# A change to a kernel

A Trainium2 kernel in raw Bass. Each change is traced through the code before it is run; then its result is given, and at the end why.

## The inputs

From the reference program:

~~~python
kernel_name = 'mk_perceiver_d1_seqx_r8_b6b185'
~~~

The reference program's inputs, by name, type and shape:

~~~text
x: float32 [16, 32, 512]
ctx_4096: float32 [16, 512, 512]
L0_xattn_W_lin1: float32 [64, 256]
L0_xattn_b_lin1: float32 [64]
L0_xattn_W_lin2: float32 [64, 256]
L0_xattn_b_lin2: float32 [64]
L0_xattn_W_conv1: float32 [32, 64]
L0_xattn_W_conv2: float32 [64, 64]
L0_xattn_W_conv3: float32 [32, 128]
L0_attn_norm_w: float32 [512]
L0_attn_in_proj_w: float32 [18560, 512]
L0_attn_conv_w: float32 [10240, 4]
L0_attn_conv_b: float32 [10240]
L0_attn_dt_bias: float32 [128]
L0_attn_A_log: float32 [128]
L0_attn_Dp: float32 [128]
L0_attn_gnorm_w: float32 [8192]
L0_attn_out_proj_w: float32 [512, 8192]
L0_ffn_w1q: float32 [1376, 128]
L0_ffn_a1: float32 [2, 512]
L0_ffn_b1: float32 [1376, 2]
L0_ffn_w3q: float32 [1376, 128]
L0_ffn_a3: float32 [2, 512]
L0_ffn_b3: float32 [1376, 2]
L0_ffn_w2q: float32 [512, 344]
L0_ffn_a2: float32 [2, 1376]
L0_ffn_b2: float32 [512, 2]
~~~

## The kernel

This version passes the check below. Parts that the changes do not touch are left out, as marked.

~~~python
from contextlib import ExitStack
import concourse.bass as bass
from concourse import mybir
F32 = mybir.dt.float32
F16 = mybir.dt.float16
BF16 = mybir.dt.bfloat16
I32 = mybir.dt.int32
ALU = mybir.AluOpType
ACT = mybir.ActivationFunctionType
X = mybir.AxisListType.X
B, S, D = 16, 32, 512
N = D
C = S
NT = N // 128
M = 4
K = 10
HALF = K // 2
BITS = 10
LEAD = HALF
PTS = 3
SUBS = 15
# ... lines 22 to 30 stand in the diff
EXT = (LEAD + 1) * K + N + HALF - 1
EPS = 1e-5
SLOPE = 0.2
HEADS, HD, GR, NST, TAPS = 128, 64, 8, 128, 4
INNER = HEADS * HD
TOK = B * S
TT = TOK // 128
DT = D // 128
# ... lines 39 to 69 left out
    def link(ins):
        count[0] += 1
        ins.then_inc(sem, 1)
        eng.wait_ge(sem, count[0])
        return ins
    return link
def norm_and_keys(nc, io, scratch, mv_key, st_key, keys_in, weights, latn, fixed):
    with ExitStack() as ctx:
        def sb(name, shape, dt=F32):
            return ctx.enter_context(nc.sbuf_tensor(name, shape, dt))
        used = []
        def sem(name):
            used.append(ctx.enter_context(nc.semaphore(name)))
            return used[-1]
# ... lines 84 to 96 left out
        P64 = B * N // 128
# ... lines 98 to 103 left out
        kp = sb("kp", [128, 4, P64], I32)
        pi = sb("pi", [128, 3, 4, P64], I32)
        pf = sb("pf", [128, 3, 4, P64])
        p16 = sb("p16", [128, 4, 4, P64], F16)
        ident = sb("ident_w", [128, 128])
        lin = sb("lin", [64, 2, 256])
# ... lines 110 to 116 stand in the diff
        inv = sb("inv", [128, 2])
        pw = ctx.enter_context(nc.psum_tensor("pw", [128, 2, 4, 512], F32))
        lat_in = sem("lat_in")
        co_in = sem("co_in")
        idx_in = sem("idx_in")
        fixed_in = sem("fixed_in")
        q_out = sem("q_out")
        q_in = sem("q_in")
# ... lines 125 to 133 left out
        scaled = sem("scaled")
# ... lines 135 to 145 left out
        def _(sp):
# ... lines 147 to 152 left out
            sp.dma_start(fixed["ident"][:, :], io["ident"][0:32, 0:32]).then_inc(fixed_in, 16)
            sp.wait_ge(q_ready, 1)
            sp.dma_start(scratch["q"], ci[:, :]).then_inc(q_out, 16)
            sp.wait_ge(q_out, 16)
            sp.dma_start(qin[:, :, :], scratch["q"].rearrange("(k b) n -> k (b n)", k=3)
                         .rearrange("k (p i) -> p k i", p=128)).then_inc(q_in, 16)
            sp.wait_ge(latn_ready, 1)
            sp.dma_start(scratch["f0"].rearrange("(t p) d -> p t d", p=128), latn[:, :, :]).then_inc(stored, 16)
# ... lines 161 to 170 left out
        def _(pe):
            pe.wait_ge(w_in, 16 * 7)
            for l in range(2):
                for m in range(M):
                    nc.tensor.matmul(pw[:, l, 0, 0:C], convT[:, l, :],
                                     lin[:, l, 0:128].rearrange("p (c m) -> p m c", m=M)[:, m, :],
                                     start=m == 0, stop=m == M - 1)
                nc.tensor.matmul(pw[:, l, 0, C:C + 128], convT[:, l, :], lin[:, l, 128:256], start=True, stop=True)
                nc.tensor.matmul(pw[:, l, 1, 0:1], convT[:, l, :], blin[:, l:l + 1], start=True, stop=True)\
                    .then_inc(folded, 1)
            for l, W in enumerate(weights):
                O = W["O"]
                pe.wait_ge(scaled, l + 1)
# ... lines 184 to 190 stand in the diff
            for l in range(2):
                act.dma_start(lin[:, l, :], io["lin" + str(l + 1)]).then_inc(w_in, 16)
                act.dma_start(convT[:, l, :], io["convT" + str(l + 1)]).then_inc(w_in, 16)
                act.dma_start(blin[:, l:l + 1], io["blin" + str(l + 1)]).then_inc(w_in, 16)
            act.dma_start(ident[:, :], io["ident"]).then_inc(w_in, 16)
            for m in range(M):
# ... lines 197 to 205 left out
        def _(dve):
# ... lines 207 to 248 left out
            dve.wait_ge(q_in, 16)
# ... lines 250 to 292 left out
            for part, row, unit in ((0, 0, 32.0), (1, 2, 1.0 / 32.0), (2, 1, 1.0)):
                v.tensor_scalar(p16[:, :, row, :], pf[:, part, :, :], unit, None, ALU.mult).then_inc(keys_ready, 1)
            link(v.memset(eff[:, :, :, :].rearrange("p l c m -> p l (c m)"), 0.0))
            for l, W in enumerate(weights):
                dve.wait_ge(folded, l + 1)
                link(v.tensor_copy(W["bias"][:, :], pw[:, l, 1, 0:1]))
                link(v.tensor_reduce(W["amax"][:, :], pw[:, l, 0, 0:C + 128], X, ALU.max, apply_absolute_value=True))
                link(v.tensor_scalar(W["amax"][:, :], W["amax"][:, :], 1e-30, None, ALU.max))
                link(v.reciprocal(inv[:, l:l + 1], W["amax"][:, :]))
                link(v.tensor_scalar(both[:, l, :], pw[:, l, 0, 0:C], inv[:, l:l + 1], None, ALU.mult))
                link(v.tensor_copy(coarse[:, l, :], both[:, l, :]))
# ... lines 304 to 312 stand in the diff
                link(v.tensor_copy(W["center"][:, 0:O], pw[:, l, 2, 0:O]))
                stack = W["stack"][:, :, :].rearrange("p h o -> p (h o)")
                v.tensor_copy(stack[0:96, :], pw[0:96, l, 3, 0:4 * O]).then_inc(stacked, 1)
                link(v.tensor_copy(coarse_n[96:128, l, 0:4 * O], pw[96:128, l, 3, 0:4 * O]))
                link(v.tensor_tensor(stack[96:128, :], pw[96:128, l, 3, 0:4 * O], coarse_n[96:128, l, 0:4 * O],
                                     ALU.subtract))
            dve.wait_ge(stacked, 2)
def ranks(nc, io, scratch, rank, mv_key, st_key, keys_in):
    with ExitStack() as ctx:
        def sb(name, shape, dt=F32):
            return ctx.enter_context(nc.sbuf_tensor(name, shape, dt))
        used = []
        def sem(name):
            used.append(ctx.enter_context(nc.semaphore(name)))
            return used[-1]
        sign = sb("sign", [128, 4, N], F16)
        less = sb("less", [128, 4, N], F16)
# ... lines 330 to 335 left out
        scaled = sem("scaled_r")
# ... lines 337 to 357 left out
        def _(dve):
            v = nc.vector
            with dve.Fori(0, B) as b:
                for t in range(NT):
                    for m in (1, 3):
                        dve.wait_ge(compared, b * (M * NT) + (t * M + m + 1))
                        dve.wait_ge(counted, b * (2 * NT) + (2 * t + m // 2 + 1))
                        v.tensor_scalar(less[:, (2 * t + m // 2) % 4, :], diff[:, t % 2, m, :], 0.0, 0.0, ALU.is_lt,
                                        ALU.add, accum_out=rank[:, bass.ds(b + m * B, 1), t]).then_inc(counted, 1)
            dve.wait_ge(signed, B * 2 * NT + 4)
            v.tensor_scalar(rank[:, :, :].rearrange("p (a c) t -> p a c t", a=2)[:, :, 0:B, :], tally[:, :, :, :],
                            -0.5, (N - 1) / 2.0, ALU.mult, ALU.add).then_inc(scaled, 1)
        @block.scalar
        def _(act):
            with act.Fori(0, B) as b:
                for t in range(NT):
                    for m in (0, 2):
                        act.wait_ge(compared, b * (M * NT) + (t * M + m + 1))
                        act.wait_ge(signed, b * (2 * NT) + (2 * t + m // 2 + 1))
                        nc.scalar.activation(sign[:, (2 * t + m // 2) % 4, :], diff[:, t % 2, m, :], ACT.Sign,
                                             accum_out=tally[:, m // 2, bass.ds(b, 1), t]).then_inc(signed, 1)
# ... lines 379 to 392 left out
def gather_windows(nc, io, scratch, layer, O, feats, runs, perm, rank, fixed):
    with ExitStack() as ctx:
        def sb(name, shape, dt=F32):
            return ctx.enter_context(nc.sbuf_tensor(name + layer, shape, dt))
        used = []
        def sem(name):
            used.append(ctx.enter_context(nc.semaphore(name + "_gw" + layer)))
            return used[-1]
        H2 = EXT // 2
        ident, rep, place = (fixed[name] for name in ("ident", "rep", "place"))
        fb = sb("fb", [32, 2, N])
        t16 = sb("t16", [128, 2, NT * C], F16)
        l16 = sb("l16", [128, 2, NT * C], F16)
        onehot = sb("onehot", [128, 2, M * NT, EXT], F16)
        apart = sb("apart", [128, 3, EXT], F16)
        minus_rank = sb("minus_rank", [128, M * B, NT])
        unit = sb("unit_g", [128, 1])
        ext = sb("ext", [128, 4, EXT])
# ... lines 411 to 417 stand in the diff
        zeroed = sem("zeroed")
        f_in = [sem("f_in0"), sem("f_in1")]
        f_used = sem("f_used")
        tokens_out = sem("tokens_out")
        t16_ready = sem("t16_ready")
# ... lines 423 to 430 left out
        q_v = sem("q_v")
        q_out = [sem(f"q_out{k}") for k in range(4)]
        QV = PTS + 2
        HOT = 10
        LATE = M * NT - HOT
# ... lines 436 to 442 stand in the diff
            one = tile[:, k, at:at + 1]
            return bass.AP(one.tensor, one.offset, [one.ap[0]] + [list(d) for d in dims])
        def first(b):
            return isinstance(b, int) and b == 0
        def late(b):
            return isinstance(b, int) and b >= B - 2
        def store_centre(eng, k, r, m):
            c16 = scratch["c16"].rearrange("(m c) (a g s x) -> m s c a g x", m=2, s=SL, g=GROUPS, x=GP)
            a = bass.ds(r * (4 // SL) + k // SL, 1)
            eng.dma_start(c16[m, k % SL][:, a, :, :].rearrange("c a g x -> c (a g) x"),
                          cen16[m * C:(m + 1) * C, k, :].rearrange("c (g x) -> c g x", x=GP)).then_inc(q_out[k], 16)
        def store_windows(eng, k, r, m):
            q16 = scratch["q16"].rearrange("(a g s) (c m) x -> m s c a g x", m=M, g=GROUPS, s=SL)
            a = bass.ds(r * (4 // SL) + k // SL, 1)
            eng.dma_start(q16[m, k % SL][:, a, :, :].rearrange("c a g x -> c (a g) x"),
                          QT[m * C:(m + 1) * C, k, :, :, :, :].rearrange("c g n j u -> c g (n j u)"))\
                .then_inc(q_out[k], 16)
        @block.sync
        def _(sp):
            def step(k, at):
# ... lines 463 to 473 left out
                if at(3):
                    (b, r), k3 = at(3), (k - 3) % 4
                    sp.wait_ge(q_v, b * QV + 5 * QV)
                    for m in range(M // 2 if late(b) else M):
                        store_windows(sp, k3, r, m)
            steps(sp, step, B, 4)
            for k in range(4):
                sp.wait_ge(q_out[k], QO * (B // 4) + QO)
        @block.gpsimd
        def _(pool):
# ... lines 484 to 490 stand in the diff
        @block.vector
        def _(dve):
            v = nc.vector
            v.memset(unit[:, :], 1.0).then_inc(rank_turned, 1)
            v.tensor_scalar(minus_rank[:, :, :], rank[:, :, :], -1.0, None, ALU.mult).then_inc(rank_turned, 1)
            dve.sem_inc(l16_ready, 2)
            dve.sem_inc(q_v, 4 * QV)
            def step(k, at):
                if at(0):
                    (b, _), h = at(0), k % 2
                    dve.wait_ge(gathered, b + 1)
                    if not first(b):
                        dve.wait_ge(t16_ready, b + 1)
                        v.tensor_tensor(l16[:, h, :], ptok[:, h, 0:NT * C], t16[:, h, :],
                                        ALU.subtract).then_inc(l16_ready, 1)
                    for mt in range(HOT):
                        if first(b) and mt == HOT // 2:
                            dve.wait_ge(t16_ready, b + 1)
                            v.tensor_tensor(l16[:, h, :], ptok[:, h, 0:NT * C], t16[:, h, :],
                                            ALU.subtract).then_inc(l16_ready, 1)
                        v.tensor_scalar(onehot[:, h, mt, :], place[:, :],
                                        rank[:, bass.ds(b + perm[mt // NT] * B, 1), mt % NT], None,
                                        ALU.is_equal).then_inc(hot_ready, 1)
                if at(1):
                    (b, i), k = at(1), (k - 1) % 4
                    dve.wait_ge(zeroed, ZEROS)
                    dve.wait_ge(ext_ready, b + 3)
                    dve.wait_ge(cen_ready, b + 3)
# ... lines 519 to 525 stand in the diff
                    v.tensor_tensor(QT[:, k, LAST, :, :, 0:REST],
                                    rows(ext, k, ahead + GP * LAST, (1, PTS), (1, K), (PTS, REST)),
                                    rows(cen, k, GP * LAST, (1, PTS), (0, K), (PTS, REST)),
                                    ALU.subtract).then_inc(q_v, 1)
                    dve.wait_ge(q_v, b * QV + 5 * QV - 1)
                    v.tensor_tensor(QT[:, k, 0, :, :, 0:2], rows(ext, k, 0, (K, PTS), (1, K), (PTS * K, 2)),
                                    rows(cen, k, 0, (1, PTS), (0, K), (PTS, 2)), ALU.subtract).then_inc(q_v, 1)
            steps(dve, step, B, 4)
# ... lines 534 to 566 left out
        def _(act):
            act.sem_inc(cen_ready, 2)
            act.sem_inc(ext_ready, 2)
            act.wait_ge(zeroed, ZEROS)
# ... lines 571 to 576 left out
            def hots(b, h, j0, j1):
                if j0 == 0:
                    distance(b, 0)
                for j in range(j0, j1):
# ... lines 581 to 584 left out
                    nc.scalar.activation(onehot[:, h, HOT + j, :], apart[:, j % 3, :], ACT.Relu, scale=-1.0,
                                         bias=unit[:, :]).then_inc(late_hot, 1)
            def step(k, at):
                if at(0):
# ... lines 589 to 594 left out
                    nc.scalar.activation(t16[:, h, :], ptok[:, h, 0:NT * C], ACT.Copy).then_inc(t16_ready, 1)
# ... lines 596 to 598 left out
                if at(1):
# ... lines 600 to 602 left out
                    nc.scalar.activation(ext[:, k1, :].rearrange("p (e x) -> p e x", e=2), pext[:, k1 % 2, :, 0:H2],
                                         ACT.Copy).then_inc(ext_ready, 1)
                if at(0):
# ... lines 606 to 610 left out
                    for s0, n0, n1 in RUNS:
                        nc.scalar.activation(cen16[:, k, s0:s0 + n1 - n0], pcen[:, h, n0:n1], ACT.Copy)
                        last = nc.scalar.activation(cen[:, k, s0:s0 + n1 - n0], pcen[:, h, n0:n1], ACT.Copy)
                    last.then_inc(cen_ready, 1)
                if at(3) and late(at(3)[0]):
                    (b, r), k3 = at(3), (k - 3) % 4
                    act.wait_ge(q_v, b * QV + 5 * QV)
                    for m in range(M // 2, M):
                        store_windows(act, k3, r, m)
            steps(act, step, B, 4)
# ... lines 621 to 632 stand in the diff
        def ps(name, shape):
            return ctx.enter_context(nc.psum_tensor(name + layer, shape, F32))
        used = []
        def sem(name):
# ... lines 637 to 644 stand in the diff
        E = sb("E", [128, ND, GQ])
        Z = sb("Z", [128, ND, SUBS])
        R = sb("R", [128, ND, SUBS])
        RM = sb("RM", [128, ND, SUBS, PTS])
# ... lines 649 to 661 stand in the diff
        c_in = [sem(f"c_in{k}") for k in range(NU)]
        projected = sem("projected")
        max_ready = sem("max_ready")
        shifted = sem("shifted")
        exped = sem("exped")
        summed = sem("summed")
# ... lines 668 to 671 left out
        vs_ready = sem("vs_ready")
        mixed = sem("mixed")
        hmax_done = sem("hmax_done")
        copied = sem("copied")
        squared = sem("squared")
        ctx.callback(clear, nc, used)
        block = ctx.enter_context(nc.Block())
        def pack(r, k):
# ... lines 680 to 711 stand in the diff
            pe.sem_inc(projected, U)
            pe.sem_inc(mixed, U // SL)
# ... lines 714 to 752 stand in the diff
                    pe.wait_ge(turned, t + 1 + NA)
                    for u in range(SUBS):
                        for slot, half in strips:
                            at0 = slot * O + 32 * half
                            last = nc.tensor.matmul(pH[at0:at0 + 32, p, 32 * u:32 * u + PTS * K],
                                                    Vs[:, (first + slot) % RV, u * O + 32 * half:u * O + 32 * half + 32],
                                                    AT[:, (first + slot) % NA, 32 * u:32 * u + PTS * K],
                                                    start=False, stop=u == SUBS - 1)
                    last.then_inc(mixed, 1)
            def step(k, at):
                scores(k, at)
                mix(k, at)
            steps(pe, step, T, U)
# ... lines 766 to 794 stand in the diff
                    (t, r), k3 = at(3), (k - 3) % U
                    dve.wait_ge(probs, t + 1 + ND)
                    dve.wait_ge(mixed, pack(r, k3) + (U - NA) // SL + 1)
# ... lines 798 to 821 stand in the diff
                                            ALU.mult).then_inc(rm_ready, 1)
                    pool.wait_ge(rm_ready, t + 1)
                    pool.wait_ge(turned, t + 1 + NA - ND)
                    nc.gpsimd.tensor_tensor(subs(A[:, p, :], 32)[:, :, 0:PTS * K].rearrange("p s (n j) -> p s n j", n=PTS),
                                            subs(E[:, p, :], K).unsqueeze(2).to_broadcast([128, SUBS, PTS, K]),
                                            RM[:, p, :, :].unsqueeze(3).to_broadcast([128, SUBS, PTS, K]),
                                            ALU.mult).then_inc(probs, 1)
            steps(pool, step, T, U)
# ... lines 830 to 862 stand in the diff
            steps(act, step, T, U)
def instance_scales(v, link, dve, A, W, stat, part, mean, var, root, scale, shift, tmp, var_ready, root_ready):
    amax, bias = W["amax"][:, :], W["bias"][:, :]
    link(v.tensor_reduce(part[:, :, :], stat[:, :, :].rearrange("p a (b g) -> p a b g", g=GROUPS), X, ALU.add))
    link(v.tensor_scalar(part[:, :, :], part[:, :, :], 1.0 / (N * K), None, ALU.mult))
# ... lines 868 to 877 left out
def instance_norm(nc, io, scratch, layer, O, W, hmax, stat, w, latn):
    A = B * O // 128
    with ExitStack() as ctx:
        def sb(name, shape, dt=F32):
            return ctx.enter_context(nc.sbuf_tensor(name + layer, shape, dt))
        used = []
        def sem(name):
            used.append(ctx.enter_context(nc.semaphore(name + "_in" + layer)))
            return used[-1]
# ... lines 887 to 919 left out
        def _(act):
# ... lines 921 to 927 left out
            for q in range(TT):
                act.wait_ge(joined, q + 1)
                nc.scalar.activation(latn[:, q, :], ph[:, q, :], ACT.Copy).then_inc(kept, 1)
# ... lines 931 to 941 left out
        def _(sp):
            sp.dma_start(w[:, :, :], io["conv3"]).then_inc(w_in, 16)
            for a in range(A):
                sp.wait_ge(y_ready, a + 1)
                sp.dma_start(scratch["f1"][:, a, :], hmax[:, a * PADN:(a + 1) * PADN]).then_inc(stored, 16)
            sp.wait_ge(stored, 16 * A)
def join_features(nc, io, w, kept, f2, W, stat, x1, row):
    A = B * 2 * C // 128
    HQ = TT // 2
    with ExitStack() as ctx:
        def sb(name, shape, dt=F32):
            return ctx.enter_context(nc.sbuf_tensor(name, shape, dt))
        used = []
        def sem(name):
            used.append(ctx.enter_context(nc.semaphore(name)))
            return used[-1]
# ... lines 958 to 1072 left out
def cross_attention(nc, io, scratch, x1, row):
    with ExitStack() as ctx:
        def sb(name, shape, dt=F32):
            return ctx.enter_context(nc.sbuf_tensor(name, shape, dt))
        rank = sb("rank", [128, M * B, NT])
        fixed = {"ident": sb("ident_g", [32, 32]), "rep": sb("rep", [32, 128]), "place": sb("place", [128, EXT], F16)}
# ... lines 1079 to 1083 left out
        for layer, O in (("1", C), ("2", 2 * C)):
            W = {"center": sb("center" + layer, [128, O], F16), "stack": sb("stack" + layer, [128, 4, O], F16)}
# ... lines 1086 to 1093 left out
        for l, (layer, O, feats, runs, perm) in enumerate((
                ("1", C, f0, ((0, 0, N),), (2, 0, 3, 1)),
                ("2", 2 * C, scratch["f1"], RUNS, (1, 3, 0, 2)))):
# ... lines 1097 to 1111 left out
def mamba_prepare(nc, io, scratch, P):
    NB = 2 * GR
    LATE = TAPS - 1
    with ExitStack() as ctx:
        def sb(name, shape, dt=F32):
            return ctx.enter_context(nc.sbuf_tensor(name, shape, dt))
        used = []
        def sem(name):
            used.append(ctx.enter_context(nc.semaphore(name)))
            return used[-1]
        ident = sb("ident_p", [128, 128])
# ... lines 1123 to 1132 left out
        sp_ = sb("sp", [128, 6, TOK])
# ... lines 1134 to 1136 left out
        W = sb("W_s", [128, 4, DT, 128])
# ... lines 1138 to 1166 left out
        projected = sem("projected_s")
# ... lines 1168 to 1178 left out
        def _(sp):
            def weights(t):
                sp.dma_start(W[:, t % 4, :, :], io["in_proj"][2 * CT_ + channel(t)]).then_inc(t_in[t % 4], 16)
            sp.dma_start(ident[:, :], io["ident"]).then_inc(i_in, 16)
# ... lines 1183 to 1193 left out
        def _(act):
            def high(t):
                act.wait_ge(t_in[t % 4], 16 * (t // 4 + 1))
                if t >= 4:
                    act.wait_ge(projected, t - 3)
                nc.scalar.activation(W16[:, t % 4, 0, :, :], W[:, t % 4, :, :], ACT.Copy, scale=2.0 ** 10)\
                    .then_inc(w_high, 1)
            def tap(t):
                act.wait_ge(projected, t + 1)
# ... lines 1203 to 1218 left out
            for d in range(DT):
                act.wait_ge(hT_ready, d + 1)
                nc.scalar.activation(P["h16"][:, 0, d, :], P["hT"][:, d, :], ACT.Copy).then_inc(h_high, 1)
# ... lines 1222 to 1328 left out
        def _(pe):
# ... lines 1330 to 1350 left out
            for t in range(NB):
# ... lines 1352 to 1362 left out
                last.then_inc(projected, 1)
# ... lines 1364 to 1374 left out
            for i in range(S):
                if i < 4:
                    pe.wait_ge(conved, LATE * (NB - 3 + i))
# ... lines 1378 to 1384 left out
def mamba_mix(nc, io, scratch, P):
    T, U = CT_, TPG
    LATE = TAPS - 1
    with ExitStack() as ctx:
        def sb(name, shape, dt=F32):
            return ctx.enter_context(nc.sbuf_tensor(name, shape, dt))
        def ps(name, shape):
            return ctx.enter_context(nc.psum_tensor(name, shape, F32))
        used = []
        def sem(name):
            used.append(ctx.enter_context(nc.semaphore(name)))
            return used[-1]
        ident = sb("ident_m", [128, 128])
# ... lines 1398 to 1424 left out
        zeroed = sem("zeroed_m")
# ... lines 1426 to 1439 left out
        mixed = sem("mixed_m")
# ... lines 1441 to 1463 left out
        def _(sp):
            def step(k, at):
                if at(0):
                    t, r = at(0)
                    if isinstance(t, int) and t == 1:
                        sp.dma_start(chan[:, :, :], io["chan"]).then_inc(const_in, 16)
                        sp.dma_start(ident[:, :], io["ident"]).then_inc(const_in, 16)
# ... lines 1471 to 1475 left out
                if at(4):
                    (t, _), k3 = at(4), (k - 4) % U
                    sp.wait_ge(wo_split, t + 1)
                    sp.dma_start(Wo[:, k3 % 2, :], io["out_proj"][bass.ds(t, 1), :, :]
                                 .rearrange("a p o -> (a p) o")).then_inc(o_in[k3 % 2], 16)
            steps(sp, step, T, U)
        @block.tensor
        def _(pe):
            pe.sem_inc(gate_mm, 4)
            pe.sem_inc(hid_mm, 4)
            pe.sem_inc(mixed, 2)
# ... lines 1487 to 1493 left out
            def step(k, at):
# ... lines 1495 to 1535 left out
                if at(2):
# ... lines 1537 to 1545 left out
                    last.then_inc(mixed, 1)
            steps(pe, after_split(step), T, U)
        @block.scalar
        def _(act):
# ... lines 1550 to 1553 left out
            def step(k, at):
                if at(0):
                    t, r = at(0)
                    if isinstance(t, int) and t == 0:
                        act.wait_ge(zeroed, 4)
# ... lines 1559 to 1561 left out
                if at(3):
                    (t, r), k3 = at(3), (k - 3) % U
                    act.wait_ge(out_mm, t + 1)
                    act.wait_ge(o_in[k3 % 2], loads(k3, r))
# ... lines 1566 to 1568 left out
                    nc.scalar.activation(yw[:, k3 % 2, 0, :], yg[:, k3 % 2, :], ACT.Copy,
                                         scale=chan[:, 1, bass.ds(t, 1)]).then_inc(yw_high, 1)
                    act.wait_ge(sq_summed, t + 1)
                    nc.scalar.activation(sq[:, k3 % 2, :], yg[:, k3 % 2, :], ACT.Square).then_inc(sq_ready, 1)
# ... lines 1573 to 1576 left out
                if at(0):
# ... lines 1578 to 1580 left out
                    nc.scalar.activation(cv[:, k % 2, :, :].rearrange("p b s -> p (b s)"), pX[:, :], ACT.Identity,
                                         scale=taps[:, bass.ds(t * 5 + TAPS - 1, 1)],
                                         bias=P["conv"][:, bass.ds(t * 5 + TAPS, 1)]).then_inc(tapped, 1)
# ... lines 1584 to 1598 left out
        def _(dve):
            v = nc.vector
            v.tensor_scalar(taps[:, :], P["conv"][:, 0:CT_ * 5], 2.0 ** -10, None, ALU.mult).then_inc(zeroed, 1)
            v.memset(ones[:, :], 1.0).then_inc(zeroed, 1)
            v.memset(zero[:, :], 0.0).then_inc(zeroed, 1)
# ... lines 1604 to 1612 left out
            def step(k, at):
                if at(3):
                    (t, r), k3 = at(3), (k - 3) % U
                    dve.wait_ge(mixed, t + 3)
# ... lines 1617 to 1623 left out
                    v.tensor_tensor(yg[:, k3 % 2, :], y[:, k3 % 2, :], sg[:, k3 % 4, :], ALU.mult).then_inc(yg_ready, 1)
# ... lines 1625 to 1648 left out
                if at(1):
                    (t, r), k1 = at(1), (k - 1) % U
                    dve.wait_ge(hid_turned, t + 1)
                    dve.wait_ge(mixed, t + 1)
# ... lines 1653 to 1656 left out
                if at(3):
                    (t, r), k3 = at(3), (k - 3) % U
                    dve.wait_ge(yw_high, t + 3)
                    v.scalar_tensor_tensor(yw[:, k3 % 2, 1, :], yg[:, k3 % 2, :], chan[:, 1, bass.ds(t, 1)],
                                           yw[:, k3 % 2, 0, :], ALU.mult, ALU.subtract).then_inc(yw_ready, 1)
                    dve.wait_ge(wo_high, t + 1)
                    v.scalar_tensor_tensor(Wo16[:, k3 % 2, 1, :], Wo[:, k3 % 2, :], 2.0 ** 10,
                                           Wo16[:, k3 % 2, 0, :], ALU.mult, ALU.subtract).then_inc(wo_split, 1)
# ... lines 1665 to 1674 left out
            def split_step(k, at):
                if at(1):
                    (t, _), k1 = at(1), (k - 1) % U
                    if isinstance(t, int) and t == 1:
                        dve.wait_ge(const_in, 32)
                        v.tensor_scalar(chan[:, 1, :], chan[:, 1, :], 4.0, None, ALU.mult).then_inc(zeroed, 1)
                        dve.wait_ge(zeroed, 4)
# ... lines 1682 to 1688 left out
        def _(pool):
            pool.wait_ge(zeroed, 3)
            pool.sem_inc(mt_ready, 4)
            pool.sem_inc(sq_summed, 2)
            def step(k, at):
                if at(1):
                    (t, r), k1 = at(1), (k - 1) % U
                    pool.wait_ge(mixed, t + 1)
# ... lines 1697 to 1715 left out
def feed_forward(nc, io, scratch, P, out):
    with ExitStack() as ctx:
        def sb(name, shape, dt=F32):
            return ctx.enter_context(nc.sbuf_tensor(name, shape, dt))
        used = []
        def sem(name):
            used.append(ctx.enter_context(nc.semaphore(name)))
            return used[-1]
        HT = 4 * FR
        LR = 38
        UP = 2.0 ** 10
        ident = sb("ident_f", [128, 128])
# ... lines 1728 to 1735 left out
        rows = sb("rows_f", [LR, 4])
# ... lines 1737 to 1803 left out
        def _(sp):
            sp.dma_start(ident[:, :], io["ident"]).then_inc(i_in, 16)
# ... lines 1806 to 1808 left out
            sp.dma_start(rows[:, :], io["rows"]).then_inc(b_in, 16)
# ... lines 1810 to 1819 left out
        def _(act):
# ... lines 1821 to 1823 left out
            nc.scalar.activation(W16[:, 0, 0, :], w13[:, 0, :], ACT.Copy, scale=UP).then_inc(w_high, 1)
            nc.scalar.activation(W16[:, 1, 0, :], w13[:, 1, :], ACT.Copy, scale=UP).then_inc(w_high, 1)
            act.wait_ge(b_in, 32)
            nc.scalar.activation(bh[:, :], b13[:, :], ACT.Copy, scale=UP).then_inc(b_high, 1)
            act.wait_ge(xf_ready, 1)
            nc.scalar.activation(X16[:, 0, :], xf[:, :], ACT.Copy).then_inc(x_high, 1)
            act.wait_ge(w2_in, 48)
            nc.scalar.activation(A2[:, :, 0:2], a2[:, :, :], ACT.Copy, scale=UP).then_inc(w2_high, 1)
            nc.scalar.activation(W2[:, 0, :, :], w2[:, :, :], ACT.Copy, scale=UP).then_inc(w2_high, 1)
            for n in range(HT):
# ... lines 1834 to 1840 left out
                nc.scalar.activation(u16[:, n % 2, 0, :], u_of(n), ACT.Copy).then_inc(u_high, 1)
                if n % 4 == 3 and n >= 4:
                    act.wait_ge(uf_ready, 3 * (n // 4))
                    nc.scalar.activation(uf16[:, 0, n // 4 - 1, :], uf[:, n // 4 - 1, :], ACT.Copy).then_inc(uf_high, 1)
            act.wait_ge(uf_ready, 3 * FR)
            nc.scalar.activation(uf16[:, 0, FR - 1, :], uf[:, FR - 1, :], ACT.Copy).then_inc(uf_high, 1)
        @block.vector
        def _(dve):
# ... lines 1849 to 1880 left out
            v.scalar_tensor_tensor(B16[:, :], b13[:, :], rows[:, 2:3], bh[:, :], ALU.mult, ALU.add).then_inc(b_split, 1)
# ... lines 1882 to 1983 left out
def program(nc, io, scratch, out):
    with ExitStack() as ctx:
        def sb(name, shape):
            return ctx.enter_context(nc.sbuf_tensor(name, shape, F32))
        P = {"acc": sb("acc", [128, TT, D]), "row": sb("row", [128, 3, TT])}
        cross_attention(nc, io, scratch, P["acc"], P["row"])
        with ExitStack() as mctx:
            def msb(name, shape, dt=F32):
                return mctx.enter_context(nc.sbuf_tensor(name, shape, dt))
# ... lines 1993 to 2001 left out
def constants():
# ... lines 2003 to 2005 left out
    unit = np.repeat(np.array([32.0, 2.0 ** -10], np.float16), B)[None, None, :, None]
# ... lines 2007 to 2026 left out
def kernel(**inputs):
# ... lines 2028 to 2072 left out
    arrays.update(constants())
    arrays = {k: np.ascontiguousarray(v) for k, v in arrays.items()}
    io = {k: nc.dram_tensor("in_" + k, v.shape, mybir.dt.from_np(v.dtype), kind="ExternalInput").ap()
          for k, v in arrays.items()}
    out = nc.dram_tensor("out_0_dram", (B, S, D), F32, kind="ExternalOutput").ap()
    def dram(name, shape, dt=F32):
# ... lines 2079 to 2085 stand in the diff
    r = run(nc, [{"in_" + k: v for k, v in arrays.items()}], core_ids=[0])
    return r.results[0]["out_0_dram"]
~~~

## The check

Each version is built for the chip and then run in the instruction-level simulator with its race detector on. The run must end, and the outputs must be finite and agree with the reference within bounds. A version can fail by a data race, a semaphore race, a deadlock, NaN or inf, wrong values, a read of memory that it has not written, or a refusal by the build. The simulator fills memory that was never written with NaN and refuses most reads of bytes that still belong to an earlier tile.

## Change 1, to the kernel above

~~~diff
--- before.py
+++ after.py
@@ -22,9 +22,10 @@
 GROUPS = 12
 GP = PTS * SUBS
 PADN = GP * GROUPS
+SW = 16
 GQ = SUBS * K
-UT = 4
-UNITS = B * GROUPS // UT
+GW = SW * K
+UT = 2
 NSUB = (N - LEAD) // PTS + 2
 GC = 32 * SUBS
 RUNS = (0, 0, LEAD), (LEAD + 1, LEAD, N)
@@ -110,7 +111,7 @@
         convT = sb("convT", [64, 2, 128])
         blin = sb("blin", [64, 2])
         eff = sb("eff", [128, 2, C, M])
-        heads = sb("heads", [128, 2, 4, 4, 32])
+        heads = sb("heads", [128, 2, 4, 128])
         coarse_n = sb("coarse_n", [128, 2, 4 * 2 * C], F16)
         both = sb("both", [128, 2, C])
         coarse = sb("high_w", [128, 2, C], F16)
@@ -184,7 +185,7 @@
                 nc.tensor.transpose(pw[:, l, 2, 0:O], eff[0:O, l, :, :].rearrange("p c m -> p (c m)"), ident[0:O, 0:O])
                 for h in range(4):
                     last = nc.tensor.transpose(pw[:, l, 3, h * O:h * O + O],
-                                               heads[0:O, l, h, :, :].rearrange("p a d -> p (a d)"), ident[0:O, 0:O])
+                                               heads[0:O, l, h, :], ident[0:O, 0:O])
                 last.then_inc(turned, 1)
         @block.scalar
         def _(act):
@@ -304,9 +305,10 @@
                 copies = eff[:, l, :, :].rearrange("p c m -> p (c m)")
                 link(v.tensor_copy(copies[:, 0:C], coarse[:, l, :]))
                 link(v.tensor_tensor(copies[:, C:2 * C], both[:, l, :], coarse[:, l, :], ALU.subtract))
-                v.tensor_scalar(heads[:, l, :, :, :],
-                                pw[:, l, 0, C:C + 128].rearrange("p (h d) -> p h d", h=4).unsqueeze(2)
-                                .to_broadcast([128, 4, 4, 32]), inv[:, l:l + 1], None, ALU.mult).then_inc(scaled, 1)
+                rows = pw[:, l, 0, C:C + 128].rearrange("p (h d) -> p h d", h=4)
+                link(v.tensor_scalar(heads[:, l, :, 0:96].rearrange("p h (d n) -> p h d n", n=PTS),
+                                     rows.unsqueeze(3).to_broadcast([128, 4, 32, PTS]), inv[:, l:l + 1], None, ALU.mult))
+                v.tensor_scalar(heads[:, l, :, 96:128], rows, inv[:, l:l + 1], None, ALU.mult).then_inc(scaled, 1)
             for l, W in enumerate(weights):
                 O = W["O"]
                 dve.wait_ge(turned, l + 1)
@@ -411,7 +413,7 @@
         cen = sb("cen", [128, 4, PADN])
         cen16 = sb("cen16", [128, 4, PADN], F16)
         SL = 128 // O
-        QT = sb("QT", [128, 4, GROUPS, PTS, K, SUBS], F16)
+        QT = sb("QT", [128, 4, GROUPS, PTS, K, SW], F16)
         ptok = ctx.enter_context(nc.psum_tensor("ptok" + layer, [128, 2, 512], F32))
         pcen = ctx.enter_context(nc.psum_tensor("pcen" + layer, [128, 2, 512], F32))
         pext = ctx.enter_context(nc.psum_tensor("pext" + layer, [128, 2, 2, 512], F32))
@@ -436,7 +438,7 @@
         QO = 16 * (M + 2)
         LAST = GROUPS - 1
         REST = NSUB - SUBS * LAST
-        ZEROS = 5
+        ZEROS = 6
         ctx.callback(clear, nc, used)
         block = ctx.enter_context(nc.Block())
         def rows(tile, k, at, *dims):
@@ -484,7 +486,9 @@
             for tile in (cen, cen16):
                 nc.gpsimd.memset(tile[:, :, LEAD:LEAD + 1], 0.0).then_inc(zeroed, 1)
                 nc.gpsimd.memset(tile[:, :, N + 1:PADN], 0.0).then_inc(zeroed, 1)
-            nc.gpsimd.memset(QT[:, :, LAST, :, :, REST:].rearrange("p k n j u -> p k (n j) u"), 0.0).then_inc(zeroed, 1)
+            nc.gpsimd.memset(QT[:, :, :, :, :, SUBS:SW].rearrange("p k g n j u -> p (k g n j) u"), 0.0).then_inc(zeroed, 1)
+            nc.gpsimd.memset(QT[:, :, LAST, :, :, REST:SUBS].rearrange("p k n j u -> p k (n j) u"), 0.0)\
+                .then_inc(zeroed, 1)
             pool.wait_ge(zeroed, ZEROS)
             for k in range(4):
                 pool.sem_inc(q_out[k], QO)
@@ -519,7 +523,7 @@
                     dve.wait_ge(q_out[k], i * QO + QO)
                     ahead = LEAD * K + HALF - 1
                     for n in range(PTS):
-                        v.tensor_tensor(QT[:, k, 0:LAST, n, :, :],
+                        v.tensor_tensor(QT[:, k, 0:LAST, n, :, 0:SUBS],
                                         rows(ext, k, ahead + n, (GP, LAST), (1, K), (PTS, SUBS)),
                                         rows(cen, k, n, (GP, LAST), (0, K), (PTS, SUBS)),
                                         ALU.subtract).then_inc(q_v, 1)
@@ -621,12 +625,16 @@
 def window_attention(nc, io, scratch, layer, O, W, hmax, stat):
     T = B * GROUPS
     SL = 128 // O
-    U = 16
+    U = (8, 6)[O // C - 1]
+    NP = (2, 1)[O // C - 1]
+    ND = (4, 3)[O // C - 1]
     NU = U // UT
-    RV = 8
-    ND = 4
-    NA = 2 * SL
-    LOADS = 16 * 7
+    NH = U // SL
+    RV = NA = U
+    NB = 3
+    PB = SUBS // NB
+    ON = K + O
+    LOADS = 16 * 5
     with ExitStack() as ctx:
         def sb(name, shape, dt=F32):
             return ctx.enter_context(nc.sbuf_tensor(name + layer, shape, dt))
@@ -637,8 +645,8 @@
             used.append(ctx.enter_context(nc.semaphore(name + "_wa" + layer)))
             return used[-1]
         own = sb("own", [128, PTS])
-        QX = sb("QX", [128, NU, UT * 4, PTS, GQ], F16)
-        QD = sb("QD", [128, NU, UT * 4, GQ], F16)
+        QX = sb("QX", [128, NU, UT * 4, PTS, GW], F16)
+        QW = sb("QW", [128, NU, UT * 4, ON * SW], F16)
         CT = sb("CT", [128, NU, UT * GP], F16)
         mx = sb("mx", [128, ND, SUBS])
         Dm = sb("Dm", [128, ND, GQ])
@@ -649,13 +657,14 @@
         A = sb("Ap", [128, ND, GC])
         AT = sb("AT", [128, NA, GC])
         Vs = sb("Vs", [128, RV, SUBS * O])
-        Hs = sb("Hs", [128, 2, GP * K])
-        junk = sb("junk", [128, 2, GP * K])
-        pS = ps("pS", [128, 2, 512])
-        pV = ps("pV", [128, 2, 512 * (O // C)])
-        pH = ps("pH", [128, 2, 512])
+        Hs = sb("Hs", [128, NH, GP * K])
+        junk = sb("junk", [128, NH, GP * K])
+        pQ = ps("pQ", [128, 2, NB, 512])
+        pH = ps("pH", [128, NP, 512])
         const_in = sem("const_in")
         zeroed = [sem(f"zeroed{k}") for k in range(NU)]
+        placed = [sem(f"placed{k}") for k in range(NU)]
+        rows_zeroed = sem("rows_zeroed")
         a_zeroed = sem("a_zeroed")
         ct_zeroed = sem("ct_zeroed")
         q_in = [sem(f"q_in{k}") for k in range(NU)]
@@ -680,32 +689,39 @@
             return r * (U // SL) + k // SL
         def subs(tile, width):
             return tile.rearrange("p (s x) -> p s x", x=width)
-        def blank(k):
-            return QX[:, k, :, :, :].rearrange("p y n x -> p (y n x)").bitcast(F32)
-        def windows(tile, w, y):
-            return tile[:, w, y, :, :].rearrange("p n (j u) -> p u (n j)", u=SUBS)
-        def dense(tile, w, y):
-            return tile[:, w, y, :].rearrange("p (j u) -> p u j", u=SUBS)
+        def blank(w):
+            return QX[:, w, :, :, :].rearrange("p y n x -> p (y n x)").bitcast(F32)
+        def weights_of(k):
+            y = k % UT * 4
+            to = QW[:, k // UT, y:y + 4, K * SW:].rearrange("p h (o u) -> p h o u", u=SW)
+            return to, W["stack"][:, :, :].unsqueeze(3).to_broadcast([128, 4, O, SW])
+        def results(p):
+            return pQ[:, p, :, 0:PB * ON].rearrange("p b (s x) -> p b s x", x=ON)
+        def banks(tile, width):
+            return tile.rearrange("p (b s x) -> p b s x", b=NB, x=width)
         @block.sync
         def _(sp):
             q16 = scratch["q16"].rearrange("t (h d) (n x) -> d (t h) n x", h=4, n=PTS)
+            rows = scratch["q16"].rearrange("t (h d) (n x) -> (d n) (t h) x", h=4, n=PTS)
             c16 = scratch["c16"].rearrange("p (v x) -> p v x", x=UT * GP)
             def step(k, at):
                 if at(0) and k % UT == 0:
                     (t, r), w = at(0), k // UT
-                    if isinstance(t, int) and t < U:
+                    first = isinstance(t, int) and t < U
+                    span = bass.ds(t * 4, UT * 4)
+                    sp.wait_ge(projected, t + UT)
+                    sp.dma_start(QW[0:96, w, :, 0:GW], rows[:, span, :]).then_inc(q_in[w], 16)
+                    if first:
                         sp.wait_ge(zeroed[w], 1)
-                        sp.wait_ge(ct_zeroed, 1)
-                    sp.wait_ge(projected, t + UT)
-                    unit = bass.ds(r * NU + w, 1)
-                    span = bass.ds(t * 4, UT * 4)
                     for n in range(PTS):
-                        sp.dma_start(QX[32 * n:32 * n + 32, w, :, n, :], q16[:, span, n, :]).then_inc(q_in[w], 16)
-                        sp.dma_start(QD[32 * n:32 * n + 32, w, :, :], q16[:, span, n, :]).then_inc(q_in[w], 16)
+                        sp.dma_start(QX[n:96:PTS, w, :, n, :], q16[:, span, n, :]).then_inc(q_in[w], 16)
                     sp.dma_start(QX[96:128, w, :, :, :].rearrange("p y n x -> p y (n x)"),
                                  q16[:, span, :, :].rearrange("d y n x -> d y (n x)")).then_inc(q_in[w], 16)
+                    if first:
+                        sp.wait_ge(ct_zeroed, 1)
                     sp.wait_ge(mixed, pack(r, k + UT - 1) + 1)
-                    sp.dma_start(CT[0:2 * C, w, :], c16[:, unit, :].rearrange("p v x -> p (v x)")).then_inc(c_in[w], 16)
+                    sp.dma_start(CT[0:2 * C, w, :], c16[:, bass.ds(r * NU + w, 1), :].rearrange("p v x -> p (v x)"))\
+                        .then_inc(c_in[w], 16)
             steps(sp, step, T, U)
         @block.tensor
         def _(pe):
@@ -714,39 +730,41 @@
             pe.wait_ge(a_zeroed, 1)
             none = A[:, 0:2, :].rearrange("p k x -> p (k x)").bitcast(F16)
             for p in range(2):
-                nc.tensor.matmul(pS[:, p, :], none[:, 0:128], none[:, 0:512], start=True, stop=True)
-                for e in range(O // C):
-                    nc.tensor.matmul(pV[:, p, 512 * e:512 * e + 512], none[:, 0:128], none[:, 0:512], start=True, stop=True)
+                for b in range(NB):
+                    nc.tensor.matmul(pQ[:, p, b, :], none[:, 0:128], none[:, 0:512], start=True, stop=True)
+            pe.wait_ge(rows_zeroed, 1)
             def scores(k, at):
                 if at(0):
                     (t, r), p, w = at(0), k % 2, k // UT
+                    if isinstance(t, int) and t < U and k % UT == 0:
+                        pe.wait_ge(placed[w], UT)
                     pe.wait_ge(q_in[w], r * LOADS + LOADS)
                     pe.wait_ge(shifted, t + 1)
                     pe.wait_ge(vs_ready, t + 1)
                     for u in range(SUBS):
                         for h in range(4):
                             y = k % UT * 4 + h
-                            nc.tensor.matmul(pS[32 * h:32 * h + PTS * K, p, u * K:u * K + K],
-                                             windows(QX, w, y)[0:96, u], dense(QD, w, y)[0:96, u], start=True, stop=True)
-                        for h in range(4):
-                            y = k % UT * 4 + h
-                            last = nc.tensor.matmul(pV[32 * h:32 * h + PTS * K, p, u * O:u * O + O],
-                                                    windows(QX, w, y)[:, u], W["stack"][:, h, :], start=True, stop=True)
+                            query = QX[:, w, y, :, :].rearrange("p n (j u) -> p u (n j)", u=SW)[:, u]
+                            both = QW[:, w, y, :].rearrange("p (x u) -> p u x", u=SW)[:, u]
+                            at0 = u % PB * ON
+                            last = nc.tensor.matmul(pQ[32 * h:32 * h + PTS * K, p, u // PB, at0:at0 + ON], query, both,
+                                                    start=True, stop=True)
                     last.then_inc(projected, 1)
             def mix(k, at):
                 if at(4) and (k - 4) % SL == SL - 1:
                     t, r = at(4)
                     k3 = (k - 4) % U
-                    q, p, w, first = pack(r, k3), k3 // SL % 2, k3 // UT, k3 - SL + 1
+                    q, p, first = pack(r, k3), k3 // SL % NP, k3 - SL + 1
                     pe.wait_ge(copied, q + 1)
-                    pe.wait_ge(c_in[w], r * 16 + 16)
+                    for w in range(first // UT, k3 // UT + 1):
+                        pe.wait_ge(c_in[w], r * 16 + 16)
                     strips = [(slot, half) for slot in range(SL) for half in range(O // 32)]
                     for slot, half in strips:
                         at0 = slot * O + 32 * half
                         out = pH[at0:at0 + 32, p, 0:GC].rearrange("p (s x) -> p s x", x=32)[:, :, 0:PTS * K]\
                             .rearrange("p s (n j) -> p s n j", n=PTS)
                         c0 = (first + slot) % UT * GP
-                        ctr = CT[:, w, c0:c0 + GP].rearrange("p (s n) -> p s n", n=PTS).unsqueeze(3)\
+                        ctr = CT[:, (first + slot) // UT, c0:c0 + GP].rearrange("p (s n) -> p s n", n=PTS).unsqueeze(3)\
                             .to_broadcast([128, SUBS, PTS, K])
                         nc.tensor.matmul(out, W["center"][:, 32 * half:32 * half + 32], ctr, start=True, stop=False)
                     pe.wait_ge(vs_ready, t + 3)
@@ -766,29 +784,34 @@
         @block.vector
         def _(dve):
             v = nc.vector
-            for w in (0, 2):
+            for w in range(0, NU, 2):
                 v.memset(blank(w), 0.0).then_inc(zeroed[w], 1)
+                if w == 0:
+                    v.memset(QW[96:128, :, :, 0:GW].rearrange("p w y x -> p (w y) x"), 0.0).then_inc(rows_zeroed, 1)
+            for k in range(1, U, 3):
+                v.tensor_copy(*weights_of(k)).then_inc(placed[k // UT], 1)
             dve.sem_inc(turned, NA)
-            dve.sem_inc(hmax_done, 2)
+            dve.sem_inc(hmax_done, NH)
             dve.sem_inc(shifted, 2)
             def step(k, at):
                 if at(1):
-                    (t, _), p = at(1), (k - 1) % ND
+                    (t, _), p = at(1), (k - 1) % U % ND
                     dve.wait_ge(projected, t + 1 + U)
-                    v.tensor_reduce(mx[:, p, :], subs(pS[:, (k - 1) % 2, 0:GQ], K), X, ALU.max).then_inc(max_ready, 1)
+                    v.tensor_reduce(banks(mx[:, p, :], 1)[:, :, :, 0], results((k - 1) % 2)[:, :, :, 0:K], X, ALU.max)\
+                        .then_inc(max_ready, 1)
                 if at(2):
-                    (t, _), p = at(2), (k - 2) % ND
+                    (t, _), p = at(2), (k - 2) % U % ND
                     dve.wait_ge(exped, t + 1 + ND)
                     v.tensor_reduce(Z[:, p, :], subs(E[:, p, :], K), X, ALU.add).then_inc(summed, 1)
                 if at(1):
-                    (t, _), p = at(1), (k - 1) % ND
+                    (t, _), p = at(1), (k - 1) % U % ND
                     dve.wait_ge(max_ready, t + 1)
                     dve.wait_ge(exped, t + 1)
-                    v.tensor_tensor(subs(Dm[:, p, :], K), subs(pS[:, (k - 1) % 2, 0:GQ], K),
-                                    mx[:, p, :].unsqueeze(2).to_broadcast([128, SUBS, K]),
+                    v.tensor_tensor(banks(Dm[:, p, :], K), results((k - 1) % 2)[:, :, :, 0:K],
+                                    banks(mx[:, p, :], 1).to_broadcast([128, NB, PB, K]),
                                     ALU.subtract).then_inc(shifted, 1)
                 if at(2):
-                    (t, _), p = at(2), (k - 2) % ND
+                    (t, _), p = at(2), (k - 2) % U % ND
                     dve.wait_ge(summed, t + 1)
                     v.reciprocal(R[:, p, :], Z[:, p, :]).then_inc(r_ready, 1)
                 if at(3):
@@ -798,24 +821,26 @@
                     v.transpose(AT[:, k3 % NA, :], A[:, k3 % ND, :]).then_inc(turned, 1)
                 if at(5) and (k - 5) % SL == SL - 1:
                     (_, r), k5 = at(5), (k - 5) % U
-                    q, p = pack(r, k5), k5 // SL % 2
-                    dve.wait_ge(copied, q + 3)
-                    dve.wait_ge(squared, q + 3)
+                    q, p = pack(r, k5), k5 // SL % NH
+                    dve.wait_ge(copied, q + 1 + NP)
+                    dve.wait_ge(squared, q + 1 + NH)
                     v.tensor_reduce(hmax[:, bass.ds(q * GP, GP)],
                                     Hs[:, p, :].rearrange("p (n j) -> p n j", j=K), X, ALU.max).then_inc(hmax_done, 1)
             steps(dve, step, T, U)
         @block.gpsimd
         def _(pool):
             nc.gpsimd.memset(A[:, :, :], 0.0).then_inc(a_zeroed, 1)
+            for w in range(1, NU, 2):
+                nc.gpsimd.memset(blank(w), 0.0).then_inc(zeroed[w], 1)
             nc.gpsimd.memset(CT[:, :, :], 0.0).then_inc(ct_zeroed, 1)
-            for w in (1, 3):
-                nc.gpsimd.memset(blank(w), 0.0).then_inc(zeroed[w], 1)
+            for k in range(2, U, 3):
+                nc.gpsimd.tensor_copy(*weights_of(k)).then_inc(placed[k // UT], 1)
             pool.wait_ge(a_zeroed, 1)
             pool.wait_ge(const_in, 16)
             pool.sem_inc(probs, ND)
             def step(k, at):
                 if at(2):
-                    (t, _), p = at(2), (k - 2) % ND
+                    (t, _), p = at(2), (k - 2) % U % ND
                     pool.wait_ge(r_ready, t + 1)
                     nc.gpsimd.tensor_tensor(RM[:, p, :, :], R[:, p, :].unsqueeze(2).to_broadcast([128, SUBS, PTS]),
                                             own[:, :].unsqueeze(1).to_broadcast([128, SUBS, PTS]),
@@ -830,33 +855,36 @@
         @block.scalar
         def _(act):
             act.dma_start(own[:, :], io["own"]).then_inc(const_in, 16)
+            for k in range(0, U, 3):
+                nc.scalar.activation(*weights_of(k), ACT.Copy).then_inc(placed[k // UT], 1)
             act.sem_inc(vs_ready, 2)
             act.sem_inc(exped, ND)
-            act.sem_inc(copied, 2)
-            act.sem_inc(squared, 2)
+            act.sem_inc(copied, NP)
+            act.sem_inc(squared, NH)
             def step(k, at):
-                if at(1):
-                    (t, r), p, kv = at(1), (k - 1) % 2, (k - 1) % U
-                    act.wait_ge(projected, t + 1 + U)
-                    act.wait_ge(mixed, pack(r, kv) + 1 + (U - RV) // SL)
-                    nc.scalar.activation(Vs[:, kv % RV, :], pV[:, p, 0:SUBS * O], ACT.Copy).then_inc(vs_ready, 1)
                 if at(5) and (k - 5) % SL == SL - 1:
                     (t, r), k5 = at(5), (k - 5) % U
-                    q, p = pack(r, k5), k5 // SL % 2
-                    rows = pH[:, p, 0:GC].rearrange("p (s x) -> p s x", x=32)[:, :, 0:PTS * K]
+                    q = pack(r, k5)
+                    rows = pH[:, k5 // SL % NP, 0:GC].rearrange("p (s x) -> p s x", x=32)[:, :, 0:PTS * K]
                     act.wait_ge(mixed, q + 1 + U // SL)
                     act.wait_ge(hmax_done, q + 1)
-                    nc.scalar.activation(Hs[:, p, :].rearrange("p (s x) -> p s x", x=PTS * K), rows, ACT.Copy,
+                    nc.scalar.activation(Hs[:, k5 // SL % NH, :].rearrange("p (s x) -> p s x", x=PTS * K), rows, ACT.Copy,
                                          accum_out=stat[:, 0, bass.ds(q, 1)]).then_inc(copied, 1)
                 if at(1):
-                    (t, _), p = at(1), (k - 1) % ND
+                    (t, _), p = at(1), (k - 1) % U % ND
                     act.wait_ge(shifted, t + 3)
                     act.wait_ge(probs, t + 1)
                     nc.scalar.activation(E[:, p, :], Dm[:, p, :], ACT.Exp, scale=32.0 ** -0.5).then_inc(exped, 1)
+                if at(1):
+                    (t, r), p, kv = at(1), (k - 1) % 2, (k - 1) % U
+                    act.wait_ge(shifted, t + 3)
+                    act.wait_ge(mixed, pack(r, kv) + 1 + (U - RV) // SL)
+                    nc.scalar.activation(banks(Vs[:, kv % RV, :], O), results(p)[:, :, :, K:], ACT.Copy)\
+                        .then_inc(vs_ready, 1)
                 if at(5) and (k - 5) % SL == SL - 1:
                     (_, r), k5 = at(5), (k - 5) % U
-                    q, p = pack(r, k5), k5 // SL % 2
-                    act.wait_ge(copied, q + 3)
+                    q, p = pack(r, k5), k5 // SL % NH
+                    act.wait_ge(copied, q + 1 + NP)
                     act.wait_ge(squared, q + 1)
                     nc.scalar.activation(junk[:, p, :], Hs[:, p, :], ACT.Square,
                                          accum_out=stat[:, 1, bass.ds(q, 1)]).then_inc(squared, 1)
@@ -2079,7 +2107,7 @@
         return nc.dram_tensor("scratch_" + name, shape, dt).ap()
     scratch = {"q": dram("q", (48, N), I32), "f0": dram("f0", (B * C, N)),
                "pk": dram("pk", (M, 4, B * N), F16)}
-    scratch.update({"q16": dram("q16", (UNITS * UT, 4 * C, PTS * GQ), F16),
+    scratch.update({"q16": dram("q16", (B * GROUPS, 4 * C, PTS * GW), F16),
                     "c16": dram("c16", (2 * C, B * PADN), F16),
                     "f1": dram("f1", (128, B // 4, PADN))})
     program(nc, io, scratch, out)
~~~

### Trace

1. Hunks in order.
- Constants: `SW = 16`, `GW = 160`, `UT` 4→2, `UNITS` gone.
- Norm block: `heads` flattened to [128, 2, 4, 128], filled by two `tensor_scalar`, read by the transposes.
- Gather: `QT` last dim 15→16, `ZEROS` 5→6, a second pad memset, subtract limited to `0:SUBS`.
- Attention constants: `U` 8/6, `NP` 2/1, `ND` 4/3, `NH` 2/3, `RV = NA = U`, `NB` 3, `PB` 5, `ON` 42/74, `LOADS` 80.
- Buffers: `QD`→`QW`; `pS`,`pV`→`pQ`; `pH`, `Hs`, `junk` resized; semaphores `placed`, `rows_zeroed` added.
- Streams: sync loads, PE scores and mix, DVE slots and waits, pool copies, ACT order.
- DRAM `q16` row is PTS*GW = 480.

2. Norm block. The first write fills columns d*3+n of 0:96 from `rows.unsqueeze(3)`, 4x32x3 elements; it is linked, so DVE waits for it. The second fills 96:128 and increments `scaled`. PE waits `scaled, l + 1`, which therefore covers both. The transpose of `heads[0:O, l, h, :]` is [O,128] into [128,O]. The row order is now (d n), then d. Only one tensor input comes from PSUM, and the output is SBUF.

3. Gather. The pool increments `zeroed` 4 times for cen/cen16 and twice for QT: 6 = `ZEROS`. REST = 171-165 = 6, so bytes 6:15 of the last group and 15:16 everywhere are zeroed; DVE writes 0:15 of groups 0..10 and 0:6 of group 11 after `dve.wait_ge(zeroed, ZEROS)`. The stored row is 3*10*16 = 480, equal to the new DRAM row. The subtract output now has three free dims, as its inputs already had. QT grows 2,880 bytes per partition; the printed gather tiles total about 115 KiB, so that is small.

4. Space in attention. PSUM: pQ is 2*3 = 6 banks, pH 2 or 1: 8 or 7 banks, at most the eight that exist. Columns in a bank: 5*42 = 210 or 5*74 = 370, below 512. SBUF layer 2: QX 23,040 + QW 56,832 = 79,872 against 76,800 before; Vs loses 7,680, AT gains 3,840, Hs and junk gain 3,600, the ND tiles shrink. Net is about zero or less. Layer 1 shrinks.

5. Arithmetic of the merged matmul. QX rows d*3+n hold q only in column block n, from `QX[n:96:PTS, w, :, n, :]`; QW rows d*3+n' hold window n'. The product leaves n' = n, the correct score. Rows 96:128 of QW are zero in the score columns. In the value columns, rows 0:96 carry the high weights times q_n and rows 96:128 the low weights times q. Stack order from step 2 matches (d n). The query's (n j) merges, since the n step 160 = 10*16.

6. Are all bytes of QW written before PE reads them? Rows 0:96, columns 0:160: DMA, counted in `q_in` (1+3+1 = 5 DMAs, 80 = `LOADS`). Rows 96:128: the DVE memset, `pe.wait_ge(rows_zeroed, 1)`. Columns 160 on: copies with k = 0,3,6 (ACT), 1,4,7 (DVE), 2,5 (pool); layer 2 takes 0..5 likewise. Each `placed[w]` receives exactly two, and PE waits for `UT` = 2, the total, so mixed producers cannot satisfy it early. The areas are disjoint, so the first DMA needs no zeroing wait. QX zeroing: w = 0,2 on DVE and 1,3 (or 1) on pool; the wait on `zeroed[w]` precedes the QX DMAs. The body of `steps` is left out; these waits rely on integer t in the first round, as the old `zeroed` wait did.

7. A partition step of 3 in the QX DMA: legal? SBUF's rule of a one-row step in the Trainium skill's page "SBUF — State Buffer" is for compute engines; its DMA page says the partition comes from dim 0, and the step is in dim 0 here. The count is 32 on both sides. No printed line closes builder support for the slice entirely.

8. Load reuse. `projected` starts at U; unit t waits t+2, so scores through t+1-U are done: exactly the unit's old pair. CT at t=8 (layer 1) waits mixed 3, with pre-increment 2: pack 0, the user of tokens 0..3. Layer 2, t=6: waits 4, pre 3: pack 0, tokens 0,1. The Q loads come before that wait; pack 0 mixes at PE step 7 (or 5), needing only tiles already loaded. The new loop waits every `c_in` the pack uses: two units in layer 1, one in layer 2. No cycle here.

9. PSUM sharing. DVE and ACT now read the same pQ banks; the PSUM page of the Trainium skill says two engines on one bank and quadrant collide even for reads. Can Vs copy overlap the max or subtract? ACT waits `shifted, t + 3` with pre-increment 2, meaning subtract t has completed; it follows max t through `max_ready`. DVE next touches that half at t+2, after PE rewrote it. PE's rewrite waits `shifted, t + 1` and `vs_ready, t + 1`: both readers of t-2 are finished. No overlap remains. The initial zero matmuls of all six banks define rows 30,31 of each strip, and `start=True` clears bits without touching that data.

10. pH with NP = 1: PE waits copied q+1, pre 1, so pack q-1 is copied before q is written. ACT copies pack q-1 at its step s-1, first in the step, from PE step s-2; PE needs it at step s. Hs slots: ACT waits `hmax_done, q + 1`, pre NH, giving q-NH; hmax waits `squared, q + 1 + NH`, i.e. its own pack squared. Junk's `squared, q + 1` gives q-NH.

11. Slots with ND = 3. Exp t waits probs t-3. Subtract t waits exped t-3. R at t follows exped t, hence probs t-3, hence RM t-3. A: `turned, t + 1 + NA - ND` means turned t-3. AT and Vs wait pack(r,k)+1 with pre U//SL: the pack of t-U. Layer 2, Vs at t = s-1 needs a pack ending at most t-5, mixed at PE step t-1; ACT performs Vs t at step t+1. DVE step s takes Z(s-2) from ACT step s-1, which needs shifted s-2 from DVE step s-1. Squared is awaited in DVE step s after its subtract s-1, which ACT step s needs first. The dependency order always moves backwards, in both layers; 192 divides by 8 and 6.

12. Shapes: `results` is [128,3,5,ON]; max output [128,3,5], Dm and broadcast [128,3,5,10], Vs [128,3,5,O]. Flat order is u = 5b+s, matching `subs`. ACT and DVE reads spanning banks are allowed by the advanced-details page of the Trainium skill.

13. Weighing: no fault found. The riskiest access is the ACT read of pQ beside DVE, closed by `act.wait_ge(shifted, t + 3)`. Residual doubt lies in the stepped partition slice and the unseen `steps`. The forecast is that the check will pass.

Verdict before the run: it passes the check (chance of passing: 82 in 100).

### Result

The version passed the check. It also gave the right result on a Trainium2 chip.

## Why change 1 passed

A near version failed with a data race:

~~~text
PsumBankConflict: PSUM bank conflict (core 0): Activation READ(pQ1) and the earlier DVE READ(pQ1) both use PSUM bank 0, partitions 0-31, and nothing orders them: the earlier instruction is DVE instruction #622 and engine Activation is only synchronized with DVE instructions through #619.
Prior Instruction I-5311 : DVE TensorReduce wait:S[projected_wa1]>=9 out=[dt.float32@mx1_set:[[60, 128], [1, 15]]] in=[dt.float32@pQ1_set:[[3072, 128], [512, 3], [42, 5], [1, 10]]] op=AluOpType.max axis=AxisListType.X  update:S[max_ready_wa1]++1
[cut]
~~~

From that version to this one:

~~~diff
--- before.py
+++ after.py
@@ -863,10 +863,4 @@
             act.sem_inc(squared, NH)
             def step(k, at):
-                if at(1):
-                    (t, r), p, kv = at(1), (k - 1) % 2, (k - 1) % U
-                    act.wait_ge(projected, t + 1 + U)
-                    act.wait_ge(mixed, pack(r, kv) + 1 + (U - RV) // SL)
-                    nc.scalar.activation(banks(Vs[:, kv % RV, :], O), results(p)[:, :, :, K:], ACT.Copy)\
-                        .then_inc(vs_ready, 1)
                 if at(5) and (k - 5) % SL == SL - 1:
                     (t, r), k5 = at(5), (k - 5) % U
@@ -882,4 +876,10 @@
                     act.wait_ge(probs, t + 1)
                     nc.scalar.activation(E[:, p, :], Dm[:, p, :], ACT.Exp, scale=32.0 ** -0.5).then_inc(exped, 1)
+                if at(1):
+                    (t, r), p, kv = at(1), (k - 1) % 2, (k - 1) % U
+                    act.wait_ge(shifted, t + 3)
+                    act.wait_ge(mixed, pack(r, kv) + 1 + (U - RV) // SL)
+                    nc.scalar.activation(banks(Vs[:, kv % RV, :], O), results(p)[:, :, :, K:], ACT.Copy)\
+                        .then_inc(vs_ready, 1)
                 if at(5) and (k - 5) % SL == SL - 1:
                     (_, r), k5 = at(5), (k - 5) % U
~~~

The change merges the old `pS` and `pV` into `pQ`. In each bank, score columns `0:K` and value columns `K:` sit side by side, so DVE's max and subtract and ACT's copy to `Vs` all read the same bank and quadrants. In the kernel before the change the scores and values were separate PSUM tensors.

The PSUM skill page says two engines on one bank and quadrant collide, two reads included.

The near version let ACT go on `act.wait_ge(projected, t + 1 + U)`. At t = 0 and U = 8 that is 9, the very value the DVE reduce in the message waits for, so one PE increment released both. The message names `Activation READ(pQ1)` against that DVE read in bank 0, partitions 0-31. It does not print the ACT instruction, but the `Vs` copy is the only ACT line that reads `pQ`.

Here ACT waits `shifted, t + 3`. With `dve.sem_inc(shifted, 2)`, the value t + 3 arrives only when subtract t completes. That subtract first waits `max_ready, t + 1`, so both DVE reads are over. PE's rewrite of the half waits `shifted, t + 1` and `vs_ready, t + 1`, so both readers of tile t - 2 have finished. Whether the copy's move behind the Exp matters for correctness was not run.

The trace in hindsight. The forecast was right, and by the real cause. Step 9 decided it: it asked whether the `Vs` copy can overlap the max or subtract, and closed it with `shifted, t + 3`.

No step about ordering or layout proved false. Step 3 slips in its units: the slices 6:15 and 15:16 of the F16 tile `QT` count elements, not bytes, and the printed gather tiles come to 114,724 bytes, about 112 KiB and not 115 KiB. Neither slip bears on the forecast.

Recounted: `pQ` 6 banks plus `pH` 2 or 1; layer 2 `QX` + `QW` 23,040 + 56,832 = 79,872 bytes; `LOADS` 5 × 16 = 80; two `placed` increments per unit.

Steps 6 and 7 left doubts: `steps` is left out, and the slice `QX[n:96:PTS, ...]` had no printed line to settle it. The pass settles both for the simulator and build, and the correct chip result for the chip run made.

To carry over. When two PSUM tensors read by different engines are merged into shared banks, check that one engine's read waits for the other engine's completed read, not only for the matmul that wrote the bank; disjoint columns do not separate them.
